# A change to a kernel

A Trainium2 kernel in raw Bass. Each change is traced through the code before it is run; then its result is given, and at the end why.

## The inputs

From the reference program:

~~~python
kernel_name = 'mk_conv_preact_d4_conv_nhwc768_r4_c496a2'
~~~

The reference program's inputs, by name, type and shape:

~~~text
x: float32 [16, 14, 14, 192]
L0_conv_Wx: float32 [576, 192]
L0_conv_bx: float32 [576]
L0_conv_Wh: float32 [576, 192]
L0_conv_bh: float32 [576]
L0_conv_Wp: float32 [192, 192]
L1_conv_qkv_w: float32 [192, 576]
L1_conv_qkv_b: float32 [576]
L1_conv_proj_w: float32 [192, 192]
L1_conv_proj_b: float32 [192]
L1_conv_rel_pos_h: float32 [31, 16]
L1_conv_rel_pos_w: float32 [31, 16]
L2_conv_gate_w: float32 [8, 192]
L2_conv_fc1_w: float32 [8, 512, 192]
L2_conv_fc1_b: float32 [8, 512]
L2_conv_fc2_w: float32 [8, 192, 512]
L2_conv_fc2_b: float32 [8, 192]
L2_conv_w1_w: float32 [512, 192]
L2_conv_w1_b: float32 [512]
L2_conv_w3_w: float32 [512, 192]
L2_conv_w3_b: float32 [512]
L2_conv_w2_w: float32 [192, 512]
L2_conv_w2_b: float32 [192]
L3_conv_qkv_w: float32 [576, 192]
L3_conv_qkv_b: float32 [576]
L3_conv_proj_w: float32 [192, 192]
L3_conv_proj_b: float32 [192]
L3_conv_rel_pos_h: float32 [27, 16]
L3_conv_rel_pos_w: float32 [27, 16]
~~~

## The kernel

This version passes the check below. Parts that the changes do not touch are left out, as marked.

~~~python
import numpy as np
import concourse.bass as bass
from concourse import mybir
from contextlib import ExitStack
f32, f32r = mybir.dt.float32, mybir.dt.float32r
bf16, fp16 = mybir.dt.bfloat16, mybir.dt.float16
ALU = mybir.AluOpType
ACT = mybir.ActivationFunctionType
AXIS = mybir.AxisListType
B, H, W, C = 16, 14, 14, 192
T = H * W
N = B * T
CP, CB = 96, 2
HEADS, HD = 12, 16
PAIRS = HEADS // 2
G, GC = 32, C // 32
E, F = 8, 512
FB = F // 128
TB = 2 * T
NT = N // TB
TH = T // 2
# ... lines 22 to 39 left out
    def sem(self, name):
        self.sems.append(self.nc.alloc_semaphore(f"{self.tag}_{name}"))
        return self.sems[-1]
class GroupNorm:
    CHUNK = 4
# ... lines 45 to 60 left out
        self.x_in, self.avg_in, self.chan, self.chan2, self.mean_ready, self.var_ready = (
            s.sem(n) for n in ("x_in", "avg_in", "chan", "chan2", "mean_ready", "var_ready"))
# ... lines 63 to 66 left out
        self.low_ready = [s.sem("low0_ready"), s.sem("low1_ready")]
# ... lines 68 to 146 left out
def product3(pe, out, wh, wl, xh, xl, start=True, stop=True, blocks=CB):
    terms = [(w, x, k) for k in range(blocks) for w, x in ((wh, xh), (wl, xh), (wh, xl))]
    for n, (w, x, k) in enumerate(terms):
        last = pe.matmul(out, w(k), x(k), start=start and n == 0, stop=stop and n == len(terms) - 1)
    return last
def gru_inputs(nc, x_in, group_avg, x_sb, xh, xl, wx_dram, bx_dram, bh_dram, gates_in, cand_in, ahead):
    with Scope(nc, "gi") as s:
        w = s.sb("w", [CP, CB, 6, 128])
        wh = s.sb("wh", [CP, CB, 6, 128], f32r)
        wl = s.sb("wl", [CP, CB, 6, 128], f32r)
# ... lines 157 to 162 left out
        ahead_in = s.sem("ahead_in")
# ... lines 164 to 169 left out
        with nc.Block() as block:
# ... lines 171 to 180 left out
            def _(pool):
                norm.gpsimd(pool)
                for n in range(NT):
                    for j in range(4):
                        g = n * 4 + j
                        dst = [gates_in[:, :, p, j, 2 * n:2 * n + 2] for p in range(3)]
# ... lines 187 to 219 left out
            def _(dve):
# ... lines 221 to 228 left out
                for n in range(NT):
                    for j in range(4):
                        g = n * 4 + j
                        dst = [gates_in[:, :, p, j, 2 * n:2 * n + 2] for p in range(3)]
# ... lines 233 to 241 left out
def gru(nc, gates_in, cand_in, state, w, bhn, ident32):
    STEPS = 14
    with Scope(nc, "gru") as s:
# ... lines 245 to 250 left out
        ident, bhs = s.sb("ident", [128, 128], bf16), s.sb("bhs", [128, 2, B])
# ... lines 252 to 272 left out
                def link(ins):
                    step[0] += 1
                    ins.then_inc(prep, 1)
                    dve.wait_ge(prep, step[0])
# ... lines 277 to 426 left out
def gru_layer(nc, ins, x_in, y_out):
    with Scope(nc, "l0") as s:
        x_sb = s.sb("x", [CP, CB, N])
        with Scope(nc, "l0g") as s3:
            gates_in = s3.sb("gates_in", [128, T, 3, 4, B], bf16)
            cand_in = s3.sb("cand_in", [128, T, 2, B])
            wh, ident, bhn = s3.sb("wh", [128, CB, 3, 2, 128]), s3.sb("ident", [128, 128]), s3.sb("bhn", [128, 2])
# ... lines 434 to 441 left out
def attention(nc, tag, x_in, group_avg, xh, xl, v, wv_dram, bv_dram, w_dram, signs_dram, rel_dram, sel_dram, ident_dram, products, sums):
# ... lines 443 to 447 left out
    with Scope(nc, tag) as s:
# ... lines 449 to 454 left out
        wh, wl = s.sb("wh", [CP + 1, CB, 128], f32r), s.sb("wl", [CP + 1, CB, 128], f32r)
# ... lines 456 to 458 left out
        ident = s.sb("ident", [128, TH])
# ... lines 460 to 470 left out
        norm = GroupNorm(s, lambda block, cols: q[block][:CP, cols].bitcast(f32), xh, xl, one_row=True,
                         place=v[:CP, :, :].rearrange("p i c -> p (i c)"))
# ... lines 473 to 504 left out
        with nc.Block() as block:
# ... lines 506 to 692 left out
            def _(act):
# ... lines 694 to 704 left out
                def step(p, i, first, last):
                    items = [] if last else items_of_step(i)
                    now = image(p, i, 1, first)
                    if now:
# ... lines 709 to 711 left out
                        for head in range(2):
                            r = 64 + 32 * head
                            act.activation(q[head][64:66, cols], ps[r:r + 2, O_BANK, :T], ACT.Copy).then_inc(x_copied, 1)
# ... lines 715 to 737 left out
            def _(dve):
                def split_w(p):
                    wp = w[:, p] if isinstance(p, int) else w[:, bass.ds(p, 1)].rearrange("c a k n -> c (a k) n")
                    dve.tensor_copy(wh[:, :, :], wp).then_inc(wh_ready, 1)
                    dve.wait_ge(wh_ready, p + 1)
                    dve.tensor_tensor(wl[:, :, :], wp, wh[:, :, :].bitcast(f32), ALU.subtract).then_inc(wl_ready, 1)
                def item(p, n):
                    dve.wait_ge(item_high, ITEMS * p + n + 1)
                    if n < NT:
                        if n % (NT // 2) == 0 and (not isinstance(p, int) or p):
                            dve.wait_ge(qk_moved[n // (NT // 2)], QK_MOVES * p)
                        dve.scalar_tensor_tensor(qk[:, n * TB:(n + 1) * TB], ps[:, item_bank(p, n), :TB], signs[:, 1:2],
                                                 hx[:, n % 2, :].bitcast(f32), ALU.mult, ALU.subtract).then_inc(item_low, 1)
                        return
                    dve.tensor_tensor(rel_out(rel, n - NT, 64), rel_in(ps, item_bank(p, n)), rel_out(rel, n - NT, 0).bitcast(f32),
                                      ALU.subtract).then_inc(item_low, 1)
                def step(p, i, first, last):
                    items = [] if last else items_of_step(i)
                    if i < B:
# ... lines 757 to 767 left out
                        dve.tensor_tensor(low, m, high, ALU.subtract).then_inc(ml_ready, 1)
# ... lines 769 to 786 left out
                def split_v(p, halves, count):
# ... lines 788 to 791 left out
                    dve.tensor_tensor(vlo, vp, vhi.bitcast(f32), ALU.subtract).then_inc(vl_ready, 1)
# ... lines 793 to 804 left out
                for i in range(2 * B):
                    dve.wait_ge(v_summed, i + 1)
                    dve.tensor_tensor(v[:TH, i, :], ps[:TH, V_BANK + i % 2, :C], bias_v, ALU.add).then_inc(v_ready, 1)
# ... lines 808 to 817 left out
def project(nc, tag, products, sums, w_dram, b_dram, x_dram, y_dram):
    KC = HEADS * 32 // 128
    SLOTS = 4
    with Scope(nc, tag) as s:
# ... lines 822 to 834 left out
        with nc.Block() as block:
            @block.sync
            def _(sp):
# ... lines 838 to 840 left out
                for n in range(NT):
# ... lines 842 to 845 left out
                    sp.dma_start(xin[:, n % SLOTS, :, :], x_dram[:, :, cols]).then_inc(slot_in[n % SLOTS], 16)
                    if n == 0:
                        sp.wait_ge(rec_stored, 16)
                    for h in range(4):
                        sp.dma_start(rin[32 * h:32 * h + 32, n % SLOTS, :, :],
                                     sums.rearrange("(a k h) n -> h a k n", a=1, h=4)[h, :, :, cols].to_broadcast([32, KC, TB])).then_inc(slot_in[n % SLOTS], 16)
# ... lines 852 to 854 left out
            def _(act):
                act.wait_ge(rec_ready, 1)
                act.dma_start(sums.rearrange("h n -> (h n)").rearrange("(p f) -> p f", p=128), rec[:, :]).then_inc(rec_stored, 16)
                for n in range(NT):
                    act.wait_ge(added, 2 * n + 2)
                    act.dma_start(y_dram[:, :, n * TB:(n + 1) * TB], y[:, n % 2, :, :]).then_inc(stored[n % 2], 16)
# ... lines 861 to 893 left out
def attention_layer(nc, tag, ins, x_in, y_out, scratch):
    with Scope(nc, tag) as s:
        xh, xl = s.sb("xh", [CP + 1, CB, N], f32r), s.sb("xl", [CP + 1, CB, N], f32r)
        v = s.sb("v", [128, 2 * B, C])
        attention(nc, tag + "a", x_in, ins["group_avg"], xh, xl, v, ins[tag + "_wv"], ins[tag + "_bv"], ins[tag + "_wqk"], ins["signs"], ins[tag + "_rel"],
                  ins["sel"], ins["ident98"],
                  scratch["products"], scratch["sums"])
    project(nc, tag + "p", scratch["products"], scratch["sums"], ins[tag + "_wo"], ins[tag + "_bo"], x_in, y_out)
HALVES = 2 * B
LANES = 128
BLOCKS = (2 * N + E * (LANES - 1)) // LANES
EXPERT = 2 * F + F + FB * C + F + FB * C
# ... lines 906 to 912 stand in the diff
MAGIC = 1.5 * 2.0 ** 23
class Arena:
# ... lines 915 to 918 left out
    def place(self, at, *shape, dt=f32):
        self.count += 1
        return self.nc.alloc_sbuf_tensor_at(f"{self.name}_{self.count}", [128, *shape], dt, offset=self.base + 4 * at)
# ... lines 922 to 928 stand in the diff
    xn = arena.place(2 * N, 2, 2, T)
    rows = arena.place(2 * N + 4 * T, SLOTS, 2, 128)
    with Scope(nc, "ro") as s:
# ... lines 932 to 938 left out
        x_in, const_in = [s.sem(f"x_in{n}") for n in range(B // CHUNK)], s.sem("const_in")
        chan, chan2, eps_ready, mean_ready, mean_copied, dev_ready, dev2, spread_ready, var_ready = (
            s.sem(n) for n in "chan chan2 eps_ready mean_ready mean_copied dev_ready dev2 spread_ready var_ready".split())
        std_ready, rstd_ready, shift_ready, xn_ready, xh_ready = (
# ... lines 943 to 949 stand in the diff
        def part(b, a):
            n, cols = image(b)
            return packed(n, a)[:, cols]
        with nc.Block() as block:
            @block.sync
            def _(sp):
                sp.dma_start(avg[:, :, :, :], ins["avg128"]).then_inc(const_in, 16)
                sp.dma_start(g[:, :, :], ins["gate128"]).then_inc(const_in, 16)
                sp.dma_start(ident[:, :], ins["ident128"]).then_inc(const_in, 16)
                for n, loaded in enumerate(x_in):
                    cols = slice(n * CHUNK * T, (n + 1) * CHUNK * T)
# ... lines 961 to 968 stand in the diff
                    else:
# ... lines 970 to 980 stand in the diff
                    pool.tensor_tensor(part(b, LB)[:64], xn[:64, 1, b % 2, :], part(b, XB)[:64].bitcast(f32),
                                       ALU.subtract).then_inc(lb_ready, 1)
# ... lines 983 to 1012 left out
            @block.scalar
            def _(act):
# ... lines 1015 to 1020 stand in the diff
                        for k, a in ((1, XB), (0, XA)):
                            act.activation(part(b, a), x[:, k, b * T:(b + 1) * T], ACT.Identity, scale=rstd[:, k, b:b + 1],
                                           bias=shift[:, k, b:b + 1]).then_inc(xh_ready, 1)
                    if b >= 2:
# ... lines 1025 to 1028 left out
                        act.activation(logits[:TH, i, :], ps[:TH, i % 4, 128:152], ACT.Copy).then_inc(even_rows, 1)
                        act.activation(rows[:TH, i % SLOTS, :, :], ps[:TH, i % 4, :304].rearrange("p (k c) -> p k c", k=2)[:, :, :128],
                                       ACT.Copy).then_inc(even_rows, 1)
            @block.vector
            def _(dve):
                dve.memset(eps[:, :], EPS).then_inc(eps_ready, 1)
                for b in range(B):
                    if b % CHUNK == 0:
                        dve.wait_ge(x_in[b // CHUNK], 48)
# ... lines 1038 to 1044 left out
                dve.tensor_copy(ra[:, 0:128], ident[:, :]).then_inc(const_ready, 1)
                dve.tensor_copy(ra[:, 128:136], g[:, 0, :]).then_inc(const_ready, 1)
                dve.tensor_copy(rb[:, E:], ident[:, :]).then_inc(const_ready, 1)
# ... lines 1048 to 1051 left out
                dve.tensor_tensor(dev[:, :, :], mv[:, :, :, 0], mean[:, :, :], ALU.subtract).then_inc(dev_ready, 1)
# ... lines 1053 to 1057 left out
                dve.tensor_tensor(ra[:, 136:144], g[:, 0, :], ra[:, 128:136].bitcast(f32), ALU.subtract).then_inc(gate_ready, 1)
                dve.tensor_copy(rl[:, :E], g[:64, 1, :]).then_inc(gate_ready, 1)
                dve.tensor_copy(rl[:, E:E + 64], ident[:64, :64]).then_inc(gate_ready, 1)
                dve.tensor_copy(rl[:, E + 64:], ident[:64, :64]).then_inc(gate_ready, 1)
                dve.tensor_tensor(rb[64:128, :E], g[64:128, 1, :], rb[64:128, :E].bitcast(f32), ALU.subtract).then_inc(gate_ready, 1)
# ... lines 1063 to 1068 left out
                for b in range(B + 3):
# ... lines 1070 to 1076 left out
                    if 1 <= b <= B:
# ... lines 1078 to 1080 left out
                        dve.tensor_tensor(part(c, LA), xn[:, 0, c % 2, :], part(c, XA).bitcast(f32), ALU.subtract).then_inc(la_ready, 1)
                    if b >= 3:
                        i = 2 * (b - 3) + 1
                        dve.wait_ge(turned, i + 1)
                        dve.tensor_copy(logits[:TH, i, :], ps[:TH, i % 4, 128:152]).then_inc(odd_rows, 1)
                        if i >= SLOTS:
                            dve.wait_ge(stored[i % SLOTS], 16 * (i // SLOTS))
                        dve.tensor_copy(rows[:TH, i % SLOTS, :, :],
                                        ps[:TH, i % 4, :304].rearrange("p (k c) -> p k c", k=2)[:, :, :128]).then_inc(odd_rows, 1)
def product_packed(pe, out, wh, wl, packed):
    xa, xb, la, lb = packed
    pe.matmul(out, wh(0), xa, start=True, stop=False)
    pe.matmul(out, wl, xa, start=False, stop=False)
# ... lines 1094 to 1111 stand in the diff
    hg = arena.place(AT_TILES, 2, F)
    hgh, hgl = arena.place(AT_TILES + 2 * F, 2, F, dt=f32r), arena.place(AT_TILES + 4 * F, 2, F, dt=f32r)
    yg = arena.place(AT_TILES + 6 * F, OUTS, C)
    xs = arena.place(ARENA - 2 * N, 2, N)
    y1, y2 = (arena.place(n * 3 * GROUP * C, 3, GROUP, C) for n in range(2))
    ym = arena.place(6 * GROUP * C, 2, GROUP, C)
    with Scope(nc, "mx") as s:
        const = s.sb("const", [128, 128 + 2 * BLOCKS + 64 + 25 + 64 + 1 + TH])
        first = s.sb("first", [128, E])
        b13, b2 = s.sb("b13", [128, 2, FB]), s.sb("b2", [128, 2])
# ... lines 1122 to 1124 left out
        tmp = s.sb("tmp", [128, E * C], f32r)
# ... lines 1126 to 1128 left out
        m1, m2, km, e2, den, w1, w2 = (s.sb(n, [128, HALVES]) for n in "m1 m2 km e2 den w1 w2".split())
        count, blocks_of, base, ends, base_slot = (s.sb(n, [128, E]) for n in "count blocks_of base ends base_slot".split())
        over_steps, before = s.sb("over_steps", [128, E, 25]), s.sb("before", [128, E, E])
        slot, block_no, lane = (s.sb(n, [128, 2, HALVES]) for n in "slot block_no lane".split())
# ... lines 1133 to 1140 left out
        iota_lane, iota_block, spare_row, earlier, steps, codes, index, lower_f = cut
        ps = s.ps("ps", 8)
        ps_1, ps_3, ps_d = ps[:, 0:2, :], ps[:, 2:4, :], ps[:, 4:6, :]
        ps_rank, ps_total, ps_ids = ps[:TH, 6, :HALVES * E], ps[:, 6, HALVES * E:2 * HALVES * E], ps[:, 7, :2 * BLOCKS]
        ps_u, ps_h = ps[:, 0:2, :], ps[:, 2:4, :]
        ps_x, ps_y = ps[:, 4:6, :256], ps[:, 6:8, :C]
        const_in, small_in, raw_in = s.sem("const_in"), s.sem("small_in"), [s.sem(f"raw_in{e}") for e in range(E)]
        chain, chosen_ready, e2_ready, m_diff = (s.sem(n) for n in "chain chosen_ready e2_ready m_diff".split())
# ... lines 1149 to 1156 stand in the diff
        gathered, scattered = [s.sem(f"gathered{n}") for n in range(GATHERS)], [s.sem(f"scattered{n}") for n in range(OUTS)]
        x_turned, bh_ready, bl_ready, up_summed, gelu_ready, h_turned = (
            s.sem(n) for n in "x_turned bh_ready bl_ready up_summed gelu_ready h_turned".split())
# ... lines 1160 to 1164 left out
        with nc.Block() as block:
            @block.sync
            def _(sp):
                sp.dma_start(const[:, :], ins["dispatch"]).then_inc(const_in, 16)
                sp.dma_start(first[:TH, :], ins["first"]).then_inc(const_in, 16)
                sp.dma_start(b13[:, :, :], ins["b13"]).then_inc(small_in, 16)
                sp.dma_start(b2[:, :], ins["b2_128"]).then_inc(small_in, 16)
                sp.dma_start(eb2_raw[:, :, :], ins["fc2_b2"]).then_inc(small_in, 16)
                def expert(e):
                    sp.dma_start(raw[e][:, :], ins["experts"][e]).then_inc(raw_in[e], 16)
                for t in range(NT):
                    cols = slice(t * TB, (t + 1) * TB)
                    if t >= 3:
                        sp.wait_ge(stored[t % 3], 32 * (t // 3))
# ... lines 1179 to 1193 stand in the diff
                        sp.wait_ge(y_ready, 2 * t)
                        for k, (at, width) in enumerate(CHUNKS):
                            sp.dma_start(y_dram[at:at + width, (t - 1) * TB:t * TB], yx[:width, (t - 1) % 3, k, :]).then_inc(stored[(t - 1) % 3], 16)
                sp.wait_ge(summed3, 28)
                expert(7)
                sp.wait_ge(y_ready, 2 * NT)
                for k, (at, width) in enumerate(CHUNKS):
                    sp.dma_start(y_dram[at:at + width, (NT - 1) * TB:], yx[:width, (NT - 1) % 3, k, :]).then_inc(stored[(NT - 1) % 3], 16)
                for n in range(3):
                    sp.wait_ge(stored[n], 32 * ((NT - n + 2) // 3))
                for k, (at, width) in enumerate(CHUNKS):
                    sp.dma_start(xs[:width, k, :], y_dram[at:at + width, :]).then_inc(xs_in, 16)
                for n in range(OUTS):
                    sp.wait_ge(scattered[n], 16 * (BLOCKS // OUTS))
                for n in range(HALVES // GROUP):
                    if n >= 3:
                        sp.wait_ge(mixed, GROUP * (n - 2))
                    for k, y in ((0, y1), (1, y2)):
                        first_row = k * N + n * GROUP * TH
                        sp.dma_start(y[:TH, n % 3, :, :],
                                     picked_dram[first_row:first_row + GROUP * TH].rearrange("(i t) c -> t i c", t=TH)).then_inc(pair_in[n % 3], 16)
                    if n >= 2:
                        sp.wait_ge(added, 2 * (n - 1))
                        for k, (at, width) in enumerate(CHUNKS):
                            cols = slice((n - 2) * TB, (n - 1) * TB)
                            sp.dma_start(y_dram[at:at + width, cols], xs[:width, k, cols]).then_inc(done, 16)
                sp.wait_ge(added, 2 * NT)
                for k, (at, width) in enumerate(CHUNKS):
                    cols = slice((NT - 2) * TB, NT * TB)
                    sp.dma_start(y_dram[at:at + width, cols], xs[:width, k, cols]).then_inc(done, 16)
                sp.wait_ge(done, 32 * (NT - 1))
            @block.gpsimd
            def _(pool):
                pool.memset(ones[:, :], 1.0).then_inc(bf_ready, 1)
# ... lines 1228 to 1246 stand in the diff
                        if n >= GATHERS:
                            pool.wait_ge(x_turned, n - GATHERS + 1)
                        pool.indirect_dma_start(xg[:, n % GATHERS, :], None, rows_dram[:, :],
                                                bass.IndirectOffsetOnAxis(ap=source[:, n:n + 1], axis=0)).then_inc(gathered[n % GATHERS], 16)
                    if n >= LAG:
                        b = n - LAG
                        pool.wait_ge(yg_ready, b + 1)
                        pool.indirect_dma_start(picked_dram[:, :], bass.IndirectOffsetOnAxis(ap=target[:, b:b + 1], axis=0),
                                                yg[:, b % OUTS, :], None).then_inc(scattered[b % OUTS], 16)
            @block.tensor
            def _(pe):
                def down(t):
                    pe.wait_ge(hh_ready, 4 * t + 4)
                    pe.wait_ge(hl_ready, 4 * t + 4)
                    for m, cols, width in down_of(t):
                        if t >= 1:
                            pe.wait_ge(y_ready, 2 * t + m - 1)
                        product3(pe, ps_d[:width, m, :TB], lambda k: w2h[:, k, cols], lambda k: w2l[:, k, cols],
                                 lambda k: hh[:, t % 2, k, :], lambda k: hl[:, t % 2, k, :], blocks=FB).then_inc(down_summed, 1)
                def rank_choices():
# ... lines 1267 to 1270 left out
                    pe.matmul(ps_rank, lower[:TH, :], flat, start=True, stop=False, skip_group_check=True)
                    for d in range(1, HALVES):
# ... lines 1273 to 1285 stand in the diff
                        rows = slice(f * 128, (f + 1) * 128)
                        if i >= 2:
                            pe.wait_ge(h32_ready, i - 1)
                        for a, out, ready in ((0, ps_1, summed1), (1, ps_3, summed3)):
                            product_packed(pe, out[:, i % 2, :TB], lambda k: wh[:, a, k, rows], wl[:, a, rows],
                                           [packed(t, n) for n in range(4)]).then_inc(ready, 1)
                        if i == 1:
# ... lines 1293 to 1301 stand in the diff
                    pe.wait_ge(gathered[b % GATHERS], 16 * (b // GATHERS + 1))
                    if b >= 2:
                        pe.wait_ge(bl_ready, 2 * (b - 1))
                    for k in range(2):
                        last = pe.transpose(ps_x[:, b % 2, k * 128:(k + 1) * 128], xg[:, b % GATHERS, k * 128:(k + 1) * 128], ident[:, :])
                    last.then_inc(x_turned, 1)
                def up(b, e):
# ... lines 1309 to 1319 left out
                    pe.matmul(out, lb, w(F), start=False, stop=True).then_inc(up_summed, 1)
# ... lines 1321 to 1327 left out
                def weigh(b, e):
# ... lines 1329 to 1332 left out
                    def w(at, f):
                        return experts[:, bass.ds(e, 1), at + f * C:at + (f + 1) * C].rearrange("p a f -> p (a f)")
                    pe.matmul(out, ones2[:, :], eb2[:, bass.ds(e, 1), :].rearrange("p a c -> p (a c)"), start=True, stop=False)
                    for f in range(FB):
                        tok = slice(f * 128, (f + 1) * 128)
                        pe.matmul(out, hgh[:, b % 2, tok], w(W2H, f), start=False, stop=False)
# ... lines 1339 to 1345 stand in the diff
                turn_rows(0)
                e_up, e_next, e_down = None, None, None
                for n in range(BLOCKS + 2):
                    if n + 1 < BLOCKS:
                        turn_rows(n + 1)
                    e_down, e_next = e_next, e_up
                    if n < BLOCKS:
# ... lines 1353 to 1358 left out
                for n in range(NT):
                    for j in range(GROUP):
# ... lines 1361 to 1364 left out
                        for k, (at, width) in enumerate(CHUNKS):
                            last = pe.transpose(ps[:width, 2 * (n % 2) + k, j * TH:(j + 1) * TH], ym[:TH, n % 2, j, at:at + width], ident[:TH, :TH])
                        last.then_inc(y_turned, 1)
            @block.scalar
            def _(act):
# ... lines 1370 to 1381 stand in the diff
                for i in range(4 * NT + 1):
                    if i < 4 * NT:
# ... lines 1384 to 1387 left out
                    if i >= 1:
                        j = i - 1
                        t, f = j // 4, j % 4
                        act.wait_ge(h32_ready, j + 1)
# ... lines 1392 to 1401 stand in the diff
                        act.wait_ge(up_summed, b - 1)
                    act.activation(bh[:, b % 2, :], ps_x[:, b % 2, :], ACT.Copy).then_inc(bh_ready, 1)
                high(0)
                for n in range(BLOCKS + 1):
                    if n + 1 < BLOCKS:
                        high(n + 1)
                    if n < BLOCKS:
# ... lines 1409 to 1412 left out
                    if n >= 1:
# ... lines 1414 to 1417 left out
                        act.activation(hgh[:, b % 2, :], ps_h[:, b % 2, :], ACT.Copy).then_inc(hgh_ready, 1)
                for i in range(HALVES):
# ... lines 1420 to 1423 left out
                    act.activation(ym[:TH, n % 2, j, :], y1[:TH, n % 3, j, :], ACT.Copy, scale=w1[:TH, i:i + 1]).then_inc(scaled, 1)
            @block.vector
            def _(dve):
                linked = [0]
                def link(ins_):
                    linked[0] += 1
                    ins_.then_inc(chain, 1)
                    dve.wait_ge(chain, linked[0])
                def over(x, width=E):
                    return x[:TH, :].rearrange("p (i a) -> p i a", a=1).to_broadcast([TH, HALVES, width])
# ... lines 1434 to 1440 left out
                def choose():
# ... lines 1442 to 1449 left out
                    dve.tensor_tensor(den[:TH, :], m2[:TH, :], m1[:TH, :], ALU.subtract).then_inc(m_diff, 1)
# ... lines 1451 to 1454 left out
                def allot():
# ... lines 1456 to 1473 left out
                    dve.scalar_tensor_tensor(lane[:TH, :, :].rearrange("p k i -> p (k i)"), block_no[:TH, :, :].rearrange("p k i -> p (k i)"),
                                             -float(LANES), slot[:TH, :, :].rearrange("p k i -> p (k i)"), ALU.mult, ALU.add).then_inc(slots_ready, 1)
# ... lines 1476 to 1480 left out
                def address():
                    dve.wait_ge(ids_summed, 2)
# ... lines 1483 to 1485 left out
                    link(dve.tensor_scalar(row_f[:, :], code_at[:, :], -1.0, float(TH), ALU.add, ALU.mult))
                    link(dve.tensor_tensor(row_f[:, :], row_f[:, :], place_at[:, :], ALU.add))
                    link(dve.scalar_tensor_tensor(empty[:, :], code_at[:, :], 0.0, spare_row, ALU.is_equal, ALU.mult))
                    link(dve.tensor_tensor(empty[:, :], empty[:, :], row_f[:, :], ALU.add))
                    dve.tensor_copy(target[:, :], empty[:, :]).then_inc(ids_ready, 1)
                    link(dve.tensor_scalar(wrap[:, :], code_at[:, :], float(HALVES), float(N), ALU.is_gt, ALU.mult))
                    link(dve.tensor_tensor(row_f[:, :], row_f[:, :], wrap[:, :], ALU.subtract))
# ... lines 1493 to 1515 stand in the diff
                    for m, cols, width in down_of(t):
                        dve.wait_ge(down_summed, 2 * t + m + 1)
                        x = yx[:width, t % 3, m, :]
                        dve.scalar_tensor_tensor(x, ps_d[:width, m, :TB], b2[:width, m:m + 1], x, ALU.add, ALU.add).then_inc(y_ready, 1)
                for i in range(4 * NT + 1):
                    if i < 4 * NT:
                        dve.wait_ge(summed3, i + 1)
# ... lines 1523 to 1528 left out
                    if i >= 1:
# ... lines 1530 to 1532 left out
                        dve.tensor_tensor(hl[:, t % 2, f, :], h32[:, j % 2, :], hh[:, t % 2, f, :].bitcast(f32),
                                          ALU.subtract).then_inc(hl_ready, 1)
                        if f == 3 and t >= 1:
# ... lines 1536 to 1555 stand in the diff
                        dve.wait_ge(up_summed, b - 1)
                    dve.tensor_tensor(bl[:, b % 2, :128], ps_x[:, b % 2, :128], bh[:, b % 2, :128].bitcast(f32), ALU.subtract).then_inc(bl_ready, 1)
                    dve.tensor_tensor(bl[:64, b % 2, 128:], ps_x[:64, b % 2, 128:], bh[:64, b % 2, 128:].bitcast(f32), ALU.subtract).then_inc(bl_ready, 1)
                low(0)
                for n in range(BLOCKS + 2):
                    if n + 1 < BLOCKS:
                        low(n + 1)
                    if 1 <= n <= BLOCKS:
# ... lines 1564 to 1567 left out
                        dve.tensor_tensor(hgl[:, b % 2, :], ps_h[:, b % 2, :], hgh[:, b % 2, :].bitcast(f32), ALU.subtract).then_inc(hgl_ready, 1)
# ... lines 1569 to 1575 left out
                for n in range(NT):
                    for j in range(GROUP):
# ... lines 1578 to 1580 left out
                        dve.scalar_tensor_tensor(y, y2[:TH, n % 3, j, :], w2[:TH, i:i + 1], y, ALU.mult, ALU.add).then_inc(mixed, 1)
# ... lines 1582 to 1592 left out
def experts_layer(nc, ins, x_in, y_out, scratch):
    with Scope(nc, "l2") as s:
        arena = Arena(nc, s, "l2_arena", ARENA)
# ... lines 1596 to 1603 stand in the diff
                ("rows", [N, 256]), ("picked", [2 * N + BLOCKS * LANES, C]))}
    def halves(x):
        return x.rearrange("(k p) n -> p k n", k=CB)
    gru_layer(nc, ins, ins["x"], scratch["x1"])
    attention_layer(nc, "l1", ins, scratch["x1"], halves(scratch["x2"]), scratch)
    experts_layer(nc, ins, scratch["x2"], scratch["x3"], scratch)
    attention_layer(nc, "l3", ins, halves(scratch["x3"]), out, scratch)
# ... lines 1611 to 1619 left out
def lay_out_attention(tag, wqkv, bqkv, wo, bo, rel_h, rel_w):
    o = {}
    rows = wqkv.reshape(C, 3, PAIRS, 2, HD)
# ... lines 1623 to 1646 left out
def lay_out_experts(a):
# ... lines 1648 to 1657 left out
    w2 = a["L2_conv_fc2_w"].reshape(E, C, FB, 128).transpose(0, 3, 2, 1).reshape(E, 128, FB * C)
# ... lines 1659 to 1672 left out
def lay_out(i):
# ... lines 1674 to 1682 left out
    wh = twice(a["L0_conv_Wh"].reshape(3, C, C).transpose(2, 0, 1))
# ... lines 1684 to 1696 left out
def kernel(**inputs):
# ... lines 1698 to 1701 left out
    ins = {k[3:-5]: nc.dram_tensor(k, v.shape, mybir.dt.from_np(v.dtype), kind="ExternalInput").ap() for k, v in arrays.items()}
# ... lines 1703 to 1706 left out
~~~

## The check

Each version is built for the chip and then run in the instruction-level simulator with its race detector on. The run must end, and the outputs must be finite and agree with the reference within bounds. A version can fail by a data race, a semaphore race, a deadlock, NaN or inf, wrong values, a read of memory that it has not written, or a refusal by the build. The simulator fills memory that was never written with NaN and refuses most reads of bytes that still belong to an earlier tile.

## Change 1, to the kernel above

~~~diff
--- before.py
+++ after.py
@@ -906,7 +906,7 @@
 RAW = 2 * F + F + FB * C
 CHUNKS = ((0, 128), (128, 64))
 AT_PACKED = 5 * EXPERT
-AT_ONEHOT = 3 * EXPERT
+AT_ONEHOT = 2 * EXPERT
 AT_SHARED = AT_PACKED + NT * 4 * TB
 AT_TILES = AT_SHARED + 6 * F + 2 * FB * C
 ARENA = AT_TILES + 26 * TB
@@ -922,7 +922,7 @@
 def packed_tile(arena):
     t = arena.place(AT_PACKED, NT, 4, TB, dt=f32r)
     return lambda n, a: t[:, n, a, :]
-def route(nc, ins, x_dram, arena, rows_dram, logits, ident, packed, picks):
+def route(nc, ins, x_dram, arena, rows_dram, logits, ident, packed, w13, w2s, wh, wl, w2h, w2l):
     CHUNK, SLOTS = 4, 4
     XA, XB, LA, LB = range(4)
     x = arena.place(0, 2, N)
@@ -943,7 +943,7 @@
             s.sem(n) for n in "std_ready rstd_ready shift_ready xn_ready xh_ready".split())
         la_ready, lb_ready, gate_ready, const_ready = (s.sem(n) for n in "la_ready lb_ready gate_ready const_ready".split())
         turned, even_rows, odd_rows = (s.sem(n) for n in "turned even_rows odd_rows".split())
-        ahead_in = s.sem("ahead_in")
+        ahead_in, high_ready, low_ready = s.sem("ahead_in"), s.sem("high_ready"), s.sem("low_ready")
         stored = [s.sem(f"stored{n}") for n in range(SLOTS)]
         def image(b):
             return b // 2, slice(b % 2 * T, b % 2 * T + T)
@@ -961,8 +961,8 @@
                     sp.dma_start(x[:, 0, cols], x_dram[0:128, cols]).then_inc(loaded, 16)
                     for at in (0, 64):
                         sp.dma_start(x[at:at + 64, 1, cols], x_dram[128:192, cols]).then_inc(loaded, 16)
-                for dst, src in picks:
-                    sp.dma_start(dst, src).then_inc(ahead_in, 16)
+                sp.dma_start(w13[:, :, :, :], ins["w13"]).then_inc(ahead_in, 16)
+                sp.dma_start(w2s[:, :, :], ins["w2"]).then_inc(ahead_in, 16)
                 for i in range(HALVES):
                     if i % 2 == 0:
                         sp.wait_ge(even_rows, i + 2)
@@ -970,11 +970,17 @@
                         sp.wait_ge(odd_rows, i + 1)
                     sp.dma_start(rows_dram[i * TH:(i + 1) * TH].rearrange("t (k c) -> t k c", k=2),
                                  rows[:TH, i % SLOTS, :, :]).then_inc(stored[i % SLOTS], 16)
-                sp.wait_ge(ahead_in, 16 * len(picks))
                 for slot in range(SLOTS):
                     sp.wait_ge(stored[slot], 16 * HALVES // SLOTS)
             @block.gpsimd
             def _(pool):
+                pool.wait_ge(high_ready, 2)
+                pool.tensor_tensor(wl[:, :, :], w13[:, :, 0], wh[:, :, 0, :].bitcast(f32), ALU.subtract).then_inc(low_ready, 1)
+                pool.wait_ge(low_ready, 1)
+                pool.tensor_tensor(w2l[:, :, :], w2s[:, :, :], w2h[:, :, :].bitcast(f32), ALU.subtract).then_inc(low_ready, 1)
+                pool.wait_ge(low_ready, 2)
+                pool.tensor_tensor(wh[64:128, :, 1, :], w13[64:128, :, 1], wh[64:128, :, 1, :].bitcast(f32), ALU.subtract).then_inc(low_ready, 1)
+                pool.wait_ge(low_ready, 3)
                 for b in range(B):
                     pool.wait_ge(xh_ready, 2 * b + 2)
                     pool.wait_ge(xn_ready, 2 * b + 1)
@@ -1015,6 +1021,9 @@
                 act.wait_ge(eps_ready, 1)
                 act.wait_ge(var_ready, 1)
                 act.activation(std[:, :, :].rearrange("p k b -> p (k b)"), var_sums, ACT.Sqrt, bias=eps[:, :]).then_inc(std_ready, 1)
+                act.wait_ge(ahead_in, 32)
+                act.activation(wh[:, :, :, :], w13[:, :, :, :], ACT.Copy).then_inc(high_ready, 1)
+                act.activation(w2h[:, :, :], w2s[:, :, :], ACT.Copy).then_inc(high_ready, 1)
                 act.wait_ge(shift_ready, 1)
                 for b in range(B + 2):
                     if b < B:
@@ -1094,18 +1103,16 @@
     pe.matmul(out, wh(0), la, start=False, stop=False)
     pe.matmul(out, wh(1), xb, start=False, stop=False)
     return pe.matmul(out, wh(1)[:64], lb[:64], start=False, stop=True)
-def mixture(nc, ins, x_dram, y_dram, arena, rows_dram, picked_dram, logits, ident, packed, w13, w2s):
+def mixture(nc, ins, x_dram, y_dram, arena, rows_dram, picked_dram, logits, ident, packed, wh, wl, w2h, w2l):
     GATHERS, OUTS, LAG = 6, 4, 5
     GROUP = 4
     experts, raw = arena.place(0, E, EXPERT, dt=f32r), [arena.place(e * EXPERT, RAW) for e in range(E)]
     LOW0, W2L, HIGH0, W2H = 2 * F, 3 * F, RAW, RAW + F
-    wh, wl = arena.place(AT_SHARED, 2, 2, F, dt=f32r), arena.place(AT_SHARED + 4 * F, 2, F, dt=f32r)
-    w2h, w2l = (arena.place(AT_SHARED + 6 * F + n * FB * C, FB, C, dt=f32r) for n in range(2))
     gate, h32 = arena.place(AT_TILES, 2, TB), arena.place(AT_TILES + 2 * TB, 2, TB)
     hh, hl = arena.place(AT_TILES + 4 * TB, 2, FB, TB, dt=f32r), arena.place(AT_TILES + 12 * TB, 2, FB, TB, dt=f32r)
     yx = arena.place(AT_TILES + 20 * TB, 3, 2, TB)
     lane_hot = [arena.place(AT_ONEHOT + 2048 * r, HALVES, LANES, dt=bf16) for r in range(2)]
-    block_hot = arena.place(AT_ONEHOT + 4096, HALVES, 2, BLOCKS, dt=bf16)
+    block_hot = [arena.place(AT_ONEHOT + 4096 + 1792 * r, HALVES, 2, BLOCKS, dt=bf16) for r in range(2)]
     at = AT_SHARED
     xg = arena.place(at, GATHERS, 256)
     bh, bl = arena.place(at + GATHERS * 256, 2, 256, dt=f32r), arena.place(at + GATHERS * 256 + 512, 2, 256, dt=f32r)
@@ -1149,8 +1156,7 @@
         bf_ready, ranked, slots_ready, lanes_hot, blocks_hot, ids_summed, ids_ready = (
             s.sem(n) for n in "bf_ready ranked slots_ready lanes_hot blocks_hot ids_summed ids_ready".split())
         expert_ready, bias_high, bias_ready = (s.sem(n) for n in "expert_ready bias_high bias_ready".split())
-        high_ready, low_ready = s.sem("high_ready"), s.sem("low_ready")
-        w_high, w_low = s.sem("w_high"), s.sem("w_low")
+        w_high, w_low, tail_low = s.sem("w_high"), s.sem("w_low"), s.sem("tail_low")
         summed1, summed3, g_ready, h32_ready = (s.sem(n) for n in ("summed1", "summed3", "g_ready", "h32_ready"))
         hh_ready, hl_ready, down_summed, y_ready = (s.sem(n) for n in ("hh_ready", "hl_ready", "down_summed", "y_ready"))
         xt_in, stored = [s.sem(f"xt_in{n}") for n in range(3)], [s.sem(f"stored{n}") for n in range(3)]
@@ -1179,15 +1185,15 @@
                     for k, (at, width) in enumerate(CHUNKS):
                         sp.dma_start(yx[:width, t % 3, k, :], x_dram[at:at + width, cols]).then_inc(xt_in[t % 3], 16)
                     if t == 0:
-                        for e in range(3):
+                        expert(0)
+                        expert(1)
+                    if t == 4:
+                        sp.wait_ge(ids_summed, 2)
+                        for e in range(2, 5):
                             expert(e)
-                    if t == 5:
                         sp.wait_ge(summed3, 12)
                         expert(5)
-                    if t == 7:
-                        sp.wait_ge(ids_summed, 2)
-                        expert(3)
-                        expert(4)
+                    if t == 6:
                         sp.wait_ge(summed3, 20)
                         expert(6)
                     if t >= 1:
@@ -1228,19 +1234,17 @@
                 pool.wait_ge(const_in, 32)
                 pool.tensor_copy(lower[:TH, :], lower_f[:TH, :]).then_inc(bf_ready, 1)
                 pool.memset(ones2[:, :].bitcast(f32), 1.0).then_inc(bias_ready, 1)
-                pool.wait_ge(slots_ready, 1)
-                for r in range(2):
-                    if r == 1:
-                        pool.wait_ge(ids_summed, 1)
-                    for i in range(HALVES):
-                        pool.tensor_scalar(lane_hot[r][:TH, i, :], iota_lane[:TH, :], lane[:TH, r, i:i + 1], None, ALU.is_equal).then_inc(lanes_hot, 1)
-                        pool.tensor_scalar(block_hot[:TH, i, 0, :], iota_block[:TH, :], block_no[:TH, r, i:i + 1], float(r * HALVES + i + 1),
-                                           ALU.is_equal, ALU.mult).then_inc(blocks_hot, 1)
-                        pool.tensor_scalar(block_hot[:TH, i, 1, :], iota_block[:TH, :], block_no[:TH, r, i:i + 1], index[:TH, :],
-                                           ALU.is_equal, ALU.mult).then_inc(blocks_hot, 1)
+                for e in range(E):
+                    pool.wait_ge(w_high, 2 * e + 2)
+                    pool.tensor_tensor(experts[64:128, e, :F], raw[e][64:128, :F], tmp[64:128, :F].bitcast(f32), ALU.subtract).then_inc(tail_low, 1)
+                    pool.wait_ge(tail_low, 3 * e + 1)
+                    pool.tensor_tensor(experts[96:128, e, F:2 * F], raw[e][96:128, F:2 * F], tmp[96:128, F:2 * F].bitcast(f32),
+                                       ALU.subtract).then_inc(tail_low, 1)
+                    pool.wait_ge(tail_low, 3 * e + 2)
+                    pool.tensor_copy(experts[64:96, e, F:2 * F], tmp[64:96, F:2 * F].bitcast(f32)).then_inc(tail_low, 1)
+                    pool.wait_ge(tail_low, 3 * e + 3)
                 pool.wait_ge(ids_ready, 2)
-                pool.wait_ge(low_ready, 3)
-                pool.wait_ge(down_summed, 2 * NT)
+                pool.wait_ge(summed3, 4 * NT)
                 pool.memset(bl[64:128, :, 128:256].bitcast(f32), 1.0 / 32).then_inc(tail_ready, 1)
                 for n in range(BLOCKS + LAG):
                     if n < BLOCKS:
@@ -1273,13 +1277,12 @@
                         last = pe.matmul(ps_rank[:, d * E:], ones[:TH, :TH], flat[:, :(HALVES - d) * E], start=False, stop=d == HALVES - 1, skip_group_check=True)
                     last.then_inc(ranked, 1)
                 def invert(r):
-                    pe.wait_ge(lanes_hot, HALVES * (r + 1))
-                    pe.wait_ge(blocks_hot, 2 * HALVES * (r + 1))
+                    pe.wait_ge(lanes_hot, r + 1)
+                    pe.wait_ge(blocks_hot, 2 * r + 2)
                     for i in range(HALVES):
-                        last = pe.matmul(ps_ids, lane_hot[r][:TH, i, :], block_hot[:TH, i, :, :].rearrange("p k b -> p (k b)"),
+                        last = pe.matmul(ps_ids, lane_hot[r][:TH, i, :], block_hot[r][:TH, i, :, :].rearrange("p k b -> p (k b)"),
                                          start=r == 0 and i == 0, stop=r == 1 and i == HALVES - 1)
                     last.then_inc(ids_summed, 1)
-                pe.wait_ge(low_ready, 5)
                 for t in range(NT):
                     for f in range(FB):
                         i = 4 * t + f
@@ -1293,9 +1296,8 @@
                             rank_choices()
                     if t >= 1:
                         down(t - 1)
-                    if t == 3:
+                    if t == 2:
                         invert(0)
-                    if t == 5:
                         invert(1)
                 down(NT - 1)
                 def turn_rows(b):
@@ -1339,7 +1341,8 @@
                         pe.matmul(out, hgh[:, b % 2, tok], w(W2L, f), start=False, stop=False)
                         last = pe.matmul(out, hgl[:, b % 2, tok], w(W2H, f), start=False, stop=f == FB - 1)
                     last.then_inc(out_summed, 1)
-                pe.wait_ge(w_low, 5 * E)
+                pe.wait_ge(w_low, 2 * E)
+                pe.wait_ge(tail_low, 3 * E)
                 pe.wait_ge(bias_ready, 2)
                 pe.wait_ge(expert_ready, 1)
                 pe.wait_ge(tail_ready, 1)
@@ -1370,12 +1373,12 @@
                 def round_expert(e):
                     act.wait_ge(raw_in[e], 16)
                     if e:
-                        act.wait_ge(w_low, 5 * e)
+                        act.wait_ge(tail_low, 3 * e)
                     else:
                         act.wait_ge(bias_ready, 2)
                     act.activation(experts[:, e, HIGH0:], raw[e][:, LOW0:RAW], ACT.Copy).then_inc(w_high, 1)
+                    act.activation(tmp[64:128, :2 * F], raw[e][64:128, :2 * F], ACT.Copy).then_inc(w_high, 1)
                     act.activation(experts[:64, e, :2 * F], raw[e][:64, :2 * F], ACT.Copy).then_inc(w_low, 1)
-                    act.activation(tmp[64:128, :2 * F], raw[e][64:128, :2 * F], ACT.Copy).then_inc(w_high, 1)
                 act.wait_ge(m_diff, 1)
                 act.activation(e2[:TH, :], den[:TH, :], ACT.Exp).then_inc(e2_ready, 1)
                 act.wait_ge(small_in, 48)
@@ -1392,10 +1395,9 @@
                         if f == 0 and t >= 2:
                             act.wait_ge(down_summed, 2 * t - 2)
                         act.activation(hh[:, t % 2, f, :], h32[:, j % 2, :], ACT.Copy).then_inc(hh_ready, 1)
-                    if i in (8, 10, 12):
-                        round_expert((i - 8) // 2)
-                for e in range(3, E):
-                    round_expert(e)
+                    if i in (8, 10, 22, 24, 26, 28, 30):
+                        round_expert((i - 8) // 2 if i < 12 else (i - 18) // 2)
+                round_expert(E - 1)
                 def high(b):
                     act.wait_ge(x_turned, b + 1)
                     if b >= 2:
@@ -1493,23 +1495,20 @@
                     link(dve.tensor_scalar(row_f[:, :], row_f[:, :], 0.0, None, ALU.max))
                     dve.tensor_copy(source[:, :], row_f[:, :]).then_inc(ids_ready, 1)
                 def split_expert(e):
-                    dve.wait_ge(w_high, 2 * e + 2)
-                    dve.tensor_tensor(experts[:, e, LOW0:RAW], raw[e][:, LOW0:RAW], experts[:, e, HIGH0:].bitcast(f32),
-                                      ALU.subtract).then_inc(w_low, 1)
-                    dve.tensor_tensor(experts[64:128, e, :F], raw[e][64:128, :F], tmp[64:128, :F].bitcast(f32),
-                                      ALU.subtract).then_inc(w_low, 1)
-                    dve.tensor_copy(experts[64:96, e, F:2 * F], tmp[64:96, F:2 * F].bitcast(f32)).then_inc(w_low, 1)
-                    dve.tensor_tensor(experts[96:128, e, F:2 * F], raw[e][96:128, F:2 * F], tmp[96:128, F:2 * F].bitcast(f32),
-                                      ALU.subtract).then_inc(w_low, 1)
-                for a in range(2):
-                    dve.tensor_copy(wh[:, a, :, :], w13[:, a, :, :]).then_inc(high_ready, 1)
-                    dve.wait_ge(high_ready, a + 1)
-                    dve.tensor_tensor(wl[:, a, :], w13[:, a, 0], wh[:, a, 0, :].bitcast(f32), ALU.subtract).then_inc(low_ready, 1)
-                    dve.tensor_tensor(wh[64:128, a, 1, :], w13[64:128, a, 1], wh[64:128, a, 1, :].bitcast(f32), ALU.subtract).then_inc(low_ready, 1)
-                dve.tensor_copy(w2h[:, :, :], w2s[:, :, :]).then_inc(high_ready, 1)
-                dve.wait_ge(high_ready, 3)
-                dve.tensor_tensor(w2l[:, :, :], w2s[:, :, :], w2h[:, :, :].bitcast(f32), ALU.subtract).then_inc(low_ready, 1)
-                dve.wait_ge(low_ready, 5)
+                    dve.wait_ge(w_high, 2 * e + 1)
+                    dve.tensor_tensor(experts[:, e, LOW0:RAW], raw[e][:, LOW0:RAW], experts[:, e, HIGH0:].bitcast(f32), ALU.subtract).then_inc(w_low, 1)
+                def mark_lanes(r):
+                    dve.wait_ge(slots_ready, 1)
+                    dve.tensor_tensor(lane_hot[r][:TH, :, :], over(lane[:, r, :], LANES),
+                                      iota_lane[:TH, :].rearrange("p (a l) -> p a l", a=1).to_broadcast([TH, HALVES, LANES]),
+                                      ALU.is_equal).then_inc(lanes_hot, 1)
+                def mark_blocks(r):
+                    hot = block_hot[r][:TH, :, 0, :]
+                    link(dve.tensor_tensor(hot, over(block_no[:, r, :], BLOCKS),
+                                           iota_block[:TH, :].rearrange("p (a l) -> p a l", a=1).to_broadcast([TH, HALVES, BLOCKS]), ALU.is_equal))
+                    dve.tensor_scalar(block_hot[r][:TH, :, 1, :], hot, index[:TH, :], None, ALU.mult).then_inc(blocks_hot, 1)
+                    dve.wait_ge(blocks_hot, 2 * r + 1)
+                    dve.tensor_tensor(hot, hot, over(codes[:, r * HALVES:(r + 1) * HALVES], BLOCKS), ALU.mult).then_inc(blocks_hot, 1)
                 choose()
                 def finish(t):
                     dve.wait_ge(xt_in[t % 3], 32 * (t // 3 + 1))
@@ -1536,20 +1535,23 @@
                             finish(t - 1)
                     if i == 3:
                         allot()
-                    if i == 5:
+                    if i == 2:
                         dve.wait_ge(small_in, 48)
                         link(dve.tensor_copy(eb2[:, :, :], eb2_raw[:, :, :]))
                         link(dve.tensor_copy(eb2_raw[0:1, :, :], eb2[0:1, :, :].bitcast(f32)))
                         dve.tensor_tensor(eb2[:, :, :], eb2_raw[:, :, :], eb2[:, :, :].bitcast(f32), ALU.subtract).then_inc(bias_high, 1)
                         dve.wait_ge(bias_high, 1)
                         dve.tensor_copy(eb2[0:1, :, :], eb2_raw[0:1, :, :]).then_inc(bias_ready, 1)
-                    if i in (9, 11, 13):
-                        split_expert((i - 9) // 2)
-                    if i == 27:
+                    if i in (4, 6):
+                        mark_lanes((i - 4) // 2)
+                    if i in (5, 7):
+                        mark_blocks((i - 5) // 2)
+                    if i in (9, 11, 23, 25, 27, 29, 31):
+                        split_expert((i - 9) // 2 if i < 12 else (i - 19) // 2)
+                    if i == 13:
                         address()
+                split_expert(E - 1)
                 finish(NT - 1)
-                for e in range(3, E):
-                    split_expert(e)
                 def low(b):
                     dve.wait_ge(bh_ready, b + 1)
                     if b >= 2:
@@ -1596,8 +1598,10 @@
         logits, ident = s.sb("logits", [128, HALVES, 3 * E]), s.sb("ident", [128, 128])
         w13, w2s = arena.place(AT_TILES + 4 * TB, 2, 2, F), arena.place(AT_TILES + 12 * TB, FB, C)
         packed = packed_tile(arena)
-        route(nc, ins, x_in, arena, scratch["rows"], logits, ident, packed, [(w13[:, :, :, :], ins["w13"]), (w2s[:, :, :], ins["w2"])])
-        mixture(nc, ins, x_in, y_out, arena, scratch["rows"], scratch["picked"], logits, ident, packed, w13, w2s)
+        wh, wl = arena.place(AT_SHARED, 2, 2, F, dt=f32r), arena.place(AT_SHARED + 4 * F, 2, F, dt=f32r)
+        w2h, w2l = (arena.place(AT_SHARED + 6 * F + n * FB * C, FB, C, dt=f32r) for n in range(2))
+        route(nc, ins, x_in, arena, scratch["rows"], logits, ident, packed, w13, w2s, wh, wl, w2h, w2l)
+        mixture(nc, ins, x_in, y_out, arena, scratch["rows"], scratch["picked"], logits, ident, packed, wh, wl, w2h, w2l)
 def build(nc, ins, out):
     scratch = {n: nc.dram_tensor(n, sh, f32, kind="Internal").ap() for n, sh in
                (("x1", [CP, CB, N]), ("x2", [C, N]), ("x3", [C, N]), ("products", [HEADS, 32, N]), ("sums", [HEADS, N]),
~~~

### Trace

**1. The hunks, in order.**
- AT_ONEHOT becomes 2*EXPERT.
- `route` takes w13, w2s, wh, wl, w2h and w2l, and owns `high_ready` and `low_ready`. SP loads w13 and w2s. Pool makes wl, w2l and `wh[64:128, :, 1, :]`. ACT rounds wh and w2h.
- `mixture` loses that split. `block_hot` becomes two buffers, and `tail_low` is added.
- SP loads experts 0 and 1 at t=0, 2 to 5 at t=4 and 6 at t=6.
- Pool loses the one-hot work and gains the tail work on `experts`. Its wait `down_summed` 16 becomes `summed3` 32.
- PE runs both `invert` calls at t=2. It then waits `w_low` 16 and `tail_low` 24.
- ACT reorders `round_expert` and spreads the calls over i.
- DVE gains `mark_lanes` and `mark_blocks`. It moves `address` to i=13, spreads `split_expert`, and puts `split_expert(E - 1)` before `finish(NT - 1)`.

**2. Arena offsets, in 4-byte words.** BLOCKS is 7288 // 128 = 56, EXPERT is 3584 and RAW is 2304.
- `lane_hot` takes 4096 bf16 = 2048 words each, at 7168 and 9216.
- `block_hot` takes 32*2*56 bf16 = 1792 words each, at 11264 and 13056, ending at 14848.

These lie over expert slots 2, 3 and 4 (7168 to 17920). Experts 0 and 1 end at 7168. Could a raw load hit a one-hot still being read? SP has `sp.wait_ge(ids_summed, 2)` before `for e in range(2, 5)`, and that count comes after both inversions. Closed.

Expert 5 (17920 to 21504) covers packed tiles 0 to 2, and `summed3` 12 is tiles 0 to 2. Expert 6 ends at 25088, inside tile 4, and `summed3` 20 covers it. Expert 7 ends at 28672, inside tile 6, and 28 covers it.

**3. The weight split in `route`.** w13 sits at 36640 to 38688, w2s at 39776 to 40544, and wh to w2l at 30464 to 35072. Packed ends at 30464 and rows at 8080, so none overlap. ACT waits `ahead_in` 32, which is both loads in full. Pool waits `high_ready` 2, then reads w13[:, :, 0] and wh[:, :, 0, :], both [128, 2, 512]. The in-place subtraction on partitions 64 to 127 is elementwise on SBUF, and GpSimd touches no PSUM here. Pool waits `low_ready` 3 before its image loop, so the results are complete before `route` ends. SP issues both loads before it waits for any rows, so ACT's new wait closes no cycle.

**4. The one-hots.** `over(lane[:, r, :], LANES)` is [98, 32, 128], and the iota broadcast has the same shape. In `mark_blocks` the first write is followed by `link`. The index product raises `blocks_hot` to 2r+1 and is waited for, then the in-place product by codes raises it to 2r+2. `codes` is one piece of the const tile; the 64 + 25 + 64 + 1 in the tile's width leaves it 64 columns, so the slice 32r to 32r+32 fits. Its host values are left out. Values up to 98 are exact in bf16. `slots_ready` comes from `allot` at i=3, and marking starts at i=4.

**5. Does `invert` at t=2 hang?** PE first runs `down(1)`, which waits `hl_ready` 8. DVE gives that at i=8, after `mark_blocks(1)` at i=7. DVE at i=8 needs `summed3` 9, issued at t=2, f=0, before `down(1)`. There is no cycle. `address` at i=13 needs `summed3` 14 and `ids_summed` 2, both reachable. `ps_ids` is bank 7, apart from banks 0 to 5 of the shared expert.

**6. The expert schedule.** ACT's (i-8)//2 at i=8, 10 gives 0, 1, and (i-18)//2 at 22 to 30 gives 2 to 6. DVE's (i-19)//2 at 23 to 31 gives 2 to 6. Expert 7 follows on both.
- Is raw 6 available at ACT i=30? SP reaches t=6 after `y_ready` 10, given by `finish(4)` at DVE i=24. Yes.
- Is raw 7 available? SP needs `y_ready` 14, given by `finish(6)` at DVE i=32, ahead of `split_expert(7)`. Yes.

No deadlock here.

**7. tmp and the in-place splits.** ACT writes tmp for e after `tail_low` 3e, and Pool's three operations per expert make exactly that count. DVE waits `w_high` 2e+1, the HIGH0 copy, which is all it needs. Pool waits 2e+2, after the tmp copy. ACT is a strict FIFO, so those two counts come in order. `w_low` is raised once by ACT and once by DVE per expert, and only the full 16 is waited for.

**8. Pool's earlier start.** xg, bh and bl occupy 30464 to 33024, over wh and the start of wl. w2h starts at 33536 and is untouched. `summed3` 32 is the last matmul that reads wh and wl. The weaker wait is enough for SBUF.

**9. PSUM at the turn of phases.** `ps_d` is banks 4 and 5 (`ps[:, 4:6, :]`), and `ps_x` is `ps[:, 4:6, :256]`, the same banks. DVE's `finish(7)` reads `ps_d[:width, m, :TB]` for m=0, 1 after `down_summed` 15 and 16. PE's `turn_rows(0)` transposes into `ps_x[:, 0, ...]`, bank 4, and `turn_rows(1)` into bank 5. What holds PE until `finish(7)` has read?

Inside `down(7)` the waits are `hh_ready` 32 and `hl_ready` 32, both raised before `finish(7)`, and `y_ready` 13 and 14, which cover only tiles 0 to 6. `turn_rows` waits `gathered`, and `bl_ready` only from b=2. What remains is the waits before `turn_rows(0)`.

In the passing code `w_low` 40 needed DVE's splits of experts 3 to 7, issued after `finish(NT - 1)`, so that wait implied the reads. Now `split_expert(E - 1)` stands before `finish(NT - 1)`. `w_low` 16 can be reached with both reads of `finish(7)` still to come.

**10. Could another wait restore the order?**
- `tail_low` 24 comes from Pool, fed by ACT's `w_high`.
- `tail_ready` comes from Pool after `ids_ready` and `summed3`.
- `gathered` comes from Pool's DMAs, held by the same waits.
- `bias_ready` 2 is from i=2.
- `expert_ready`'s increment is on a left-out line. The DVE lines from `finish(NT - 1)` up to `low(0)` are all printed and hold none, and `low(0)` itself waits `bh_ready`, which needs `x_turned`.

No printed wait on PE carries `y_ready` 15 or 16. SP waits `y_ready` 16, but PE waits on nothing SP does afterwards.

**11. What this means for memory.** `turn_rows(0)` writes bank 4, columns 0 to 255, on all quadrants, while DVE may be reading columns 0 to 391 of the same bank. The Trainium skill's PSUM page says that a TensorE write and a VectorE read of one bank and quadrant at once is a collision that the hardware does not arbitrate, and that the guard must be a semaphore. The bytes also overlap, so this is an unordered write after read. Bank 5 has the same gap through `turn_rows(1)`.

**12. Weighing.** Offsets, counts, shapes and the wait graph all close. The one open pair is PE's first `ps_x` transposes against the `ps_d` reads of `finish(7)`. The ordering was carried only by the removed sequence of finish before split. A race detector that follows semaphores should report it. In time the gather latency may hide the overlap. The forecast is a data race on PSUM banks 4 and 5.

Verdict before the run: it fails with a data race (chance of passing: 14 in 100).

### Result

The version failed with a data race.

~~~text
PsumBankConflict: PSUM bank conflict (core 0): PE WRITE(mx_ps) and the earlier DVE READ(mx_ps) both use PSUM bank 4, partitions 0-31, and nothing orders them: the earlier instruction is DVE instruction #3486 and engine PE is only synchronized with DVE instructions through #3485.
Prior Instruction I-18312 : DVE TensorScalarPtr wait:S[mx_down_summed]>=15 out=[dt.float32@l2_arena_24_9044_set+784:[[2352, 128], [1, 392]]] in=[dt.float32@mx_ps_set+2048:[[4096, 128], [1, 392]], dt.float32@mx_b2_set:[[2, 128], [1, 1]], dt.float32@l2_arena_24_9044_set+784:[[2352, 128], [1, 392]]] op0=AluOpType.add reverse0=False op1=AluOpType.add reverse1=False apply_transpose=False is_tensor_scalar_addr=False is_scalar_tensor_tensor=True is_tensor_tensor_scan=False negate_second_output=False  update:S[mx_y_ready]++1
Current Instruction I-10367 :  PE Matmult wait:S[mx_gathered0]>=16 out=[dt.float32@mx_ps_set+2048:[[4096, 128], [1, 128]]] in=[dt.float32@l2_ident_set:[[128, 128], [1, 128]], dt.float32@l2_arena_29_9049_set:[[1536, 128], [1, 128]]] start_tensor_calc=True stop_tensor_calc=True is_transpose=True tile_size=(128, 128) tile_position=(0, 0) 
~~~

## Trying a fix

Step 9 found it: DVE #3486, waiting `mx_down_summed` 15, is `finish(7)` at m=0 on bank 4; PE, waiting `mx_gathered0` 16, is `turn_rows(0)`, synchronized only through #3485. PE needs `y_ready` 16, which also covers m=1 and bank 5.

~~~diff
--- before.py
+++ after.py
@@ -1342,4 +1342,5 @@
                         last = pe.matmul(out, hgl[:, b % 2, tok], w(W2H, f), start=False, stop=f == FB - 1)
                     last.then_inc(out_summed, 1)
+                pe.wait_ge(y_ready, 2 * NT)
                 pe.wait_ge(w_low, 2 * E)
                 pe.wait_ge(tail_low, 3 * E)
~~~

Both reads of `finish(7)` raise `y_ready`, so 2 * NT = 16 puts them before every `ps_x` transpose. DVE needs only `down_summed` 16 and the loads, both issued before PE waits or independent of it, so no cycle arises. The early split of expert 7 stays. The gather phase has not yet run under the new schedule, and the host values of `codes` are not printed; those are the remaining risks. Chance of passing: 85 in 100.

The patched version passed the check.

The run confirms that `y_ready` 16 orders the reads before the transposes; the patched version was not run on a chip. It cures the fault and keeps the early split, giving up only a start of the bank 4 transposes between the two reads. Separate waits, 15 for bank 4 and 16 for bank 5, could serve inside `turn_rows`. "DVE needs only" is false: `split_expert(E - 1)` first waits `w_high` 15. At least one gather had landed already.

## Why change 1 failed

The rule comes from the message and the PSUM page: a TensorE write and a VectorE read of one bank and quadrant at once raise an error, and colliding reads mostly return wrong data. Before the change, `w_low` 40 protected the reads only because its last increments followed them on DVE. On a chip the results would be at risk whenever the two overlap; how often they overlap was not measured.

The trace in hindsight. The forecast was right. Steps 9 and 10 decided it, and the reported pair is the bank 4 pair of step 9.

The end of step 10 is too broad: "PE waits on nothing SP does afterwards" holds up to the row transposes, but the last PE loop turns `ym`, made from `y1`, which SP loads after `y_ready` 16. That comes too late to protect bank 4. The sentence "No printed wait on PE carries `y_ready` 15 or 16" is too broad in the same way: `turn_rows(2)` waits `bl_ready` 2, which DVE raises in `low(0)`, after `finish(7)`. That wait too comes after the first transposes into both banks.

Step 10 leaned on a left-out increment of `expert_ready`; the message confirms that nothing ordered the pair. Step 4 left the host values of `codes` open, and most of the body of `allot` is left out, though its `slots_ready` increment is printed. The failure alone settles neither, but the patched version passed with only one added wait, which supports the counts and overlaps of steps 2 to 8 in the simulator.

To carry over. When work is moved across a PSUM access on one engine, check whether a later wait on another engine had ordered that access only because the moved work's increments came after it, and look for the next access by another engine to the same bank and quadrant.
